# A change to a kernel

A Trainium2 kernel in Tile. Each change is traced through the code before it is run; then its result is given, and at the end why.

## The reference

~~~python
import numpy as np
import jax
import jax.numpy as jnp
def _softmax(x, axis=-1):
    return jax.nn.softmax(x, axis=axis)
def _gelu(x):
    return jax.nn.gelu(x, approximate=True)
def _silu(x):
    return jax.nn.silu(x)
def _sigmoid(x):
    return jax.nn.sigmoid(x)
def _layernorm(x, axis=-1, eps=1e-05):
    m = jnp.mean(x, axis=axis, keepdims=True)
    v = jnp.var(x, axis=axis, keepdims=True)
    return (x - m) / jnp.sqrt(v + eps)
def _scatter_add(tgt, idx, src, axis=0):
    return tgt.at[idx].add(src)
def _segment_sum(src, seg, n):
    return jax.ops.segment_sum(src, seg, n)
kernel_name = 'mk_gnn_preln_d1_gnn_r8_884bc8'
def setup_inputs(seed: int=0):
    np.random.seed(seed)
    _w = jnp.asarray
    def _rec_inputs():
        import jax
        import jax.numpy as jnp
        _gk = jax.random.key(seed)
        x = -0.000202 + 1 * jax.random.normal(jax.random.fold_in(_gk, 1), (12500, 128), jnp.float32)
        src = jax.random.randint(jax.random.fold_in(_gk, 2), (400000,), 0, 12500, jnp.int32)
        dst = jnp.minimum((12500 * jax.random.uniform(jax.random.fold_in(_gk, 3), (400000,)) ** 2.0).astype(jnp.int32), 99999)
        _o = jnp.argsort(dst, stable=True)
        src = src[_o]
        dst = dst[_o]
        edge_attr_32 = 0.000196303 + 1.00016 * jax.random.normal(jax.random.fold_in(_gk, 13), (400000, 32), jnp.float32)
        edge_weight1 = jax.random.uniform(jax.random.fold_in(_gk, 14), (400000, 1), jnp.float32, 0.0, 1)
        node_vec1 = jax.random.uniform(jax.random.fold_in(_gk, 15), (12500, 1), jnp.float32, 0.0, 1)
        return (x, src, dst, edge_attr_32, edge_weight1, node_vec1)
    x, src, dst, edge_attr_32, edge_weight1, node_vec1 = _rec_inputs()
    def _L0_gnn_setup():
        import jax, jax.numpy as jnp
        import numpy as np
        N, E = (6250, 100000)
        C, A_ALL, RAD_IN, FC1, FC2 = (128, 256, 32, 64, 64)
        H, AH, VH = (8, 16, 16)
        def _radial_mlp(x, w1, b1, w2, b2, w3, b3):
            x = jax.nn.silu(x @ w1 + b1)
            x = jax.nn.silu(x @ w2 + b2)
            return x @ w3 + b3
        def _smooth_leaky_relu(x, a=0.2):
            return 0.5 * (1.0 + a) * x + 0.5 * (1.0 - a) * x * (2.0 * jax.nn.sigmoid(x) - 1.0)
        def _segment_softmax(scores, seg, num_segments):
            m = jax.ops.segment_max(scores, seg, num_segments=num_segments)
            m = jnp.where(jnp.isfinite(m), m, 0.0)
            e = jnp.exp(scores - m[seg])
            s = jax.ops.segment_sum(e, seg, num_segments=num_segments)
            return e / (s[seg] + 1e-16)
        key = jax.random.key(seed)
        ks = jax.random.split(key, 16)
        def g(k, shape):
            scale = 1.0 / np.sqrt(shape[0])
            return jax.random.normal(k, shape, dtype=jnp.float32) * scale
        return {'node_input': jax.random.normal(ks[0], (N, C), dtype=jnp.float32), 'node_attr': jnp.ones((N, 1), jnp.float32), 'edge_attr': jax.random.uniform(ks[1], (E, 1), dtype=jnp.float32), 'edge_scalars': jax.random.normal(ks[2], (E, RAD_IN), dtype=jnp.float32), 'edge_src': jax.random.randint(ks[3], (E,), 0, N, dtype=jnp.int32), 'edge_dst': jax.random.randint(ks[4], (E,), 0, N, dtype=jnp.int32), 'batch': jnp.zeros((N,), jnp.int32), 'w_src': g(ks[5], (C, C)), 'b_src': jnp.zeros((C,), jnp.float32), 'w_dst': g(ks[6], (C, C)), 'fc_w1': g(ks[7], (RAD_IN, FC1)), 'fc_b1': jnp.zeros((FC1,), jnp.float32), 'fc_w2': g(ks[8], (FC1, FC2)), 'fc_b2': jnp.zeros((FC2,), jnp.float32), 'fc_w3': g(ks[9], (FC2, C)), 'fc_b3': jnp.zeros((C,), jnp.float32), 'w_sep': g(ks[10], (C, A_ALL)), 'b_sep': jnp.zeros((A_ALL,), jnp.float32), 'alpha_dot': jax.random.normal(ks[11], (1, H, AH), dtype=jnp.float32) * np.sqrt(2.0 / (H * AH)), 'w_proj': g(ks[12], (H * VH, C)), 'b_proj': jnp.zeros((C,), jnp.float32)}
    _L0_gnn_all = _L0_gnn_setup()
    _L0_gnn_in = {k: v for k, v in _L0_gnn_all.items() if k in ('w_src', 'b_src', 'w_dst', 'fc_w1', 'fc_b1', 'fc_w2', 'fc_b2', 'fc_w3', 'fc_b3', 'w_sep', 'b_sep', 'alpha_dot', 'w_proj', 'b_proj')}
    del _L0_gnn_all
    return {'x': x, 'src': src, 'dst': dst, 'edge_attr_32': edge_attr_32, 'edge_weight1': edge_weight1, 'node_vec1': node_vec1, 'L0_gnn_w_src': _L0_gnn_in['w_src'], 'L0_gnn_b_src': _L0_gnn_in['b_src'], 'L0_gnn_w_dst': _L0_gnn_in['w_dst'], 'L0_gnn_fc_w1': _L0_gnn_in['fc_w1'], 'L0_gnn_fc_b1': _L0_gnn_in['fc_b1'], 'L0_gnn_fc_w2': _L0_gnn_in['fc_w2'], 'L0_gnn_fc_b2': _L0_gnn_in['fc_b2'], 'L0_gnn_fc_w3': _L0_gnn_in['fc_w3'], 'L0_gnn_fc_b3': _L0_gnn_in['fc_b3'], 'L0_gnn_w_sep': _L0_gnn_in['w_sep'], 'L0_gnn_b_sep': _L0_gnn_in['b_sep'], 'L0_gnn_alpha_dot': _L0_gnn_in['alpha_dot'], 'L0_gnn_w_proj': _L0_gnn_in['w_proj'], 'L0_gnn_b_proj': _L0_gnn_in['b_proj']}
def reference(x, src, dst, edge_attr_32, edge_weight1, node_vec1, L0_gnn_w_src, L0_gnn_b_src, L0_gnn_w_dst, L0_gnn_fc_w1, L0_gnn_fc_b1, L0_gnn_fc_w2, L0_gnn_fc_b2, L0_gnn_fc_w3, L0_gnn_fc_b3, L0_gnn_w_sep, L0_gnn_b_sep, L0_gnn_alpha_dot, L0_gnn_w_proj, L0_gnn_b_proj):
    import jax
    import jax.numpy as jnp
    def _L0_gnn_ref(node_input, node_attr, edge_attr, edge_scalars, edge_src, edge_dst, batch, w_src, b_src, w_dst, fc_w1, fc_b1, fc_w2, fc_b2, fc_w3, fc_b3, w_sep, b_sep, alpha_dot, w_proj, b_proj):
        import jax, jax.numpy as jnp
        import numpy as np
        N, E = (6250, 100000)
        C, A_ALL, RAD_IN, FC1, FC2 = (128, 256, 32, 64, 64)
        H, AH, VH = (8, 16, 16)
        def _radial_mlp(x, w1, b1, w2, b2, w3, b3):
            x = jax.nn.silu(x @ w1 + b1)
            x = jax.nn.silu(x @ w2 + b2)
            return x @ w3 + b3
        def _smooth_leaky_relu(x, a=0.2):
            return 0.5 * (1.0 + a) * x + 0.5 * (1.0 - a) * x * (2.0 * jax.nn.sigmoid(x) - 1.0)
        def _segment_softmax(scores, seg, num_segments):
            m = jax.ops.segment_max(scores, seg, num_segments=num_segments)
            m = jnp.where(jnp.isfinite(m), m, 0.0)
            e = jnp.exp(scores - m[seg])
            s = jax.ops.segment_sum(e, seg, num_segments=num_segments)
            return e / (s[seg] + 1e-16)
        n_nodes = node_input.shape[0]
        n_edges = edge_src.shape[0]
        msg_src = node_input @ w_src + b_src
        msg_dst = node_input @ w_dst
        message = msg_src[edge_src] + msg_dst[edge_dst]
        rad_w = _radial_mlp(edge_scalars, fc_w1, fc_b1, fc_w2, fc_b2, fc_w3, fc_b3)
        message = message * edge_attr * rad_w
        message = message @ w_sep + b_sep
        msg_h = message.reshape(n_edges, H, AH + VH)
        alpha = _smooth_leaky_relu(msg_h[:, :, :AH])
        value = msg_h[:, :, AH:]
        score = jnp.einsum('ehk,ahk->eh', alpha, alpha_dot)
        att = _segment_softmax(score, edge_dst, n_nodes)[..., None]
        out = jax.ops.segment_sum(value * att, edge_dst, num_segments=n_nodes)
        out = out.reshape(n_nodes, H * VH)
        return out @ w_proj + b_proj
    batch0 = jnp.zeros((12500,), jnp.int32)
    h = jnp.maximum(_layernorm(x, axis=-1), 0.0)
    x = x + _L0_gnn_ref(h, node_vec1, edge_weight1, edge_attr_32, src, dst, batch0, L0_gnn_w_src, L0_gnn_b_src, L0_gnn_w_dst, L0_gnn_fc_w1, L0_gnn_fc_b1, L0_gnn_fc_w2, L0_gnn_fc_b2, L0_gnn_fc_w3, L0_gnn_fc_b3, L0_gnn_w_sep, L0_gnn_b_sep, L0_gnn_alpha_dot, L0_gnn_w_proj, L0_gnn_b_proj)
    return x
_drawn_inputs = setup_inputs
def setup_inputs(seed=0):
    import zlib
    import numpy as np
    out = dict(_drawn_inputs(seed))
    spreads = {'L0_gnn_b_src': (0.0, 0.8),
     'L0_gnn_fc_b1': (0.0, 0.8),
     'L0_gnn_fc_b2': (0.0, 0.304),
     'L0_gnn_fc_b3': (0.0, 0.1),
     'L0_gnn_b_sep': (0.0, 0.1),
     'L0_gnn_b_proj': (0.0, 0.1)}
    factors = {'L0_gnn_alpha_dot': 8.0}
    for name, (base, spread) in spreads.items():
        noise = np.random.default_rng([zlib.crc32(name.encode()), seed]).standard_normal(out[name].shape)
        drawn = base * np.exp(spread * noise) if base else spread * noise
        out[name] = jnp.asarray(drawn.astype(out[name].dtype))
    for name, factor in factors.items():
        out[name] = (out[name] * factor).astype(out[name].dtype)
    return out
~~~

## The kernel

This version passes the check below. Parts that the changes do not touch are left out, as marked.

~~~python
from contextlib import ExitStack
import numpy as np
import concourse.bass as bass
import concourse.tile as tile
from concourse import mybir
from concourse.bass import ds
from concourse.masks import make_identity
from concourse._compat import with_exitstack
F32 = mybir.dt.float32
BF16 = mybir.dt.bfloat16
I32 = mybir.dt.int32
AF = mybir.ActivationFunctionType
ALU = mybir.AluOpType
AX = mybir.AxisListType
PSUM = bass.MemoryType.PSUM
DRAM = bass.MemoryType.DRAM
P = 128
C = 128
H = 8
RAD = 32
BANK = 512
FC = 64
ROW = C + H
# ... lines 24 to 27 left out
TPI = 125
SORT_T = 25
CH = 4
GRP = 16
T = 128
TS = 4
SEC = T * TS
W = 64
PR = 2 * SEC
MP = 8
MQ = 2 * MP
LAG = 13
@with_exitstack
def gnn_kernel(ctx: ExitStack, tc: tile.TileContext, a: dict, out: bass.AP):
    nc = tc.nc
    x, src, dst = a["x"], a["src"], a["dst"]
    ea, ew = a["edge_attr_32"], a["edge_weight1"]
    N, E = x.shape[0], src.shape[0]
    NB = -(-N // P)
    NT = E // P
    RC = E // RP
# ... lines 49 to 54 stand in the diff
    const = ctx.enter_context(tc.tile_pool(name="const", bufs=1))
    t_src = dram.tile([N, C], F32, name="t_src")
    t_dst = dram.tile([N + W, C], F32, name="t_dst")
    agg = dram.tile([N + W, ROW], F32, name="agg")
    xb = dram.tile([N, C], F32, name="xb")
    win = dram.tile([NS * W, ROW], F32, name="win")
    obs_d = dram.tile([2 * NS, ROW], F32, name="obs_d")
    ends_d = dram.tile([1, 2 * NS + 2], I32, name="ends_d")
    max_d = dram.tile([H, 2 * NS], F32, name="max_d")
    sc_d = [dram.tile([MP // 2, P, SEC], F32, name=f"sc_d{i}") for i in range(2)]
    dstp = dram.tile([E + 2, 1], I32, name="dstp")
    same = dram.tile([1, NX + 1], BF16, name="same")
    src_s = dram.tile([E, 1], I32, name="src_s")
    ew_s = dram.tile([E, 1], F32, name="ew_s")
    ea_s = dram.tile([E, RAD], F32, name="ea_s")
    NF = N // P
    tail = N - NF * P
    assert NB == NF + 1
    XG = 14
    groups = [(t, min(t + XG, NF)) for t in range(0, NF, XG)]
    x_v = x[0:NF * P, :].rearrange("(p t) c -> p t c", t=NF)
    xb_v = xb[0:NF * P, :].rearrange("(p t) c -> p t c", t=NF)
    quads = [(t, min(t + 4, NB)) for t in range(0, NB, 4)]
    Q = len(quads)
    def rows(t):
        return P if t < NF else tail
    def blocks(t0, t1):
        return [(P, t0, min(t1, NF))] * (t0 < NF) + [(tail, NF, NB)] * (t1 > NF)
    ident = const.tile([P, P], F32, name="ident")
    make_identity(nc, ident)
# ... lines 85 to 90 left out
    bad = const.tile([1, 1], I32, name="bad")
# ... lines 92 to 98 left out
    nc.vector.tensor_scalar(part8, part, float(H), None, op0=ALU.mult)
# ... lines 100 to 104 left out
    nc.vector.scalar_tensor_tensor(spread, below, float(H), above, op0=ALU.is_lt, op1=ALU.mult)
    zc = 5
    assert N % RP == 0 and N // RP % zc == 0
    z = const.tile([RP, zc * ROW], F32, name="z")
    nc.gpsimd.memset(z, 0.0)
    base = const.tile([1, 2, NP], I32, name="base")
    def zero(i):
        av = agg[0:N, :].rearrange("(p t) c -> p (t c)", p=RP)
        nc.sync.dma_start(out=av[:, i * zc * ROW:(i + 1) * zc * ROW], in_=z)
        if i == 0:
            nc.sync.dma_start(out=agg[N:N + W, :], in_=z[:W, 0:ROW])
    NZ = N // RP // zc
    def mark():
        with tc.tile_pool(name="mark", bufs=1) as mp:
            cur = mp.tile([RP, RC], I32, name="cur")
            prev = mp.tile([RP, RC], I32, name="prev")
# ... lines 121 to 126 left out
    with tc.tile_pool(name="node", bufs=2) as np_, tc.tile_pool(name="node1", bufs=1) as n1, \
            tc.tile_pool(name="node_ps", bufs=2, space=PSUM) as nps, tc.manual_schedule():
        x_all = n1.tile([P, NB, C], F32, name="x_all")
        w_nodes = n1.tile([P, 2, C], F32, name="w_nodes")
        nc.scalar.dma_start(out=w_nodes[:, 0, :], in_=a["w_src"])
        nc.scalar.dma_start(out=w_nodes[:, 1, :], in_=a["w_dst"])
        for t0, t1 in groups:
            nc.sync.dma_start(out=x_all[:, t0:t1, :], in_=x_v[:, t0:t1, :])
        nc.vector.memset(x_all[:, NF, :], 0.0)
        nc.sync.dma_start(out=x_all[:tail, NF, :], in_=x[NF * P:, :])
# ... lines 137 to 139 left out
        w3b = const.tile([P, C], F32, name="w3b")
        b12 = const.tile([P, 2], F32, name="b12")
        CC = E // P
        ones_b = n1.tile([P, 1], BF16, name="ones_b")
        nc.vector.memset(ones_b, 1.0)
        cur = n1.tile([P, CC + 1], I32, name="cur")
# ... lines 146 to 151 stand in the diff
            ("fc_w2", [FC, FC]), ("fc_b2", [FC, 1]), ("fc_w3", [FC, C]), ("fc_b3", [C, 1]), ("w_a", [C, C]),
            ("b_a", [C, 1]), ("w_v", [C, C]), ("w_proj", [C, C]), ("b_proj", [P, C]), ("b_v", [C, 1]))}
        b_n, dot, heads, w1, b1, w2, b2, w3, b3, w_a, b_a, w_v, w_proj, b_out, b_v = wt.values()
        def load_targets():
            nc.sync.dma_start(out=cur[:, 1:CC + 1], in_=dst.rearrange("(p c) -> p c", p=P))
# ... lines 157 to 162 stand in the diff
                    at.tensor, at.offset, [[34 * SEC // 2, h], [SEC, 17], [SEC - 1, 2]]))
                at = dst[h * 17 * SEC:h * 17 * SEC + 1]
                nc.sync.dma_start(out=ends[h:NH, 0:16, :], in_=bass.AP(
                    at.tensor, at.offset, [[1, 1], [SEC, 16], [SEC - 1, 2]]))
                at = dst[(NS - 1) * SEC:(NS - 1) * SEC + 1]
                nc.sync.dma_start(out=ends[h:NH, 16, :], in_=bass.AP(
                    at.tensor, at.offset, [[1, 1], [E - 1 - (NS - 1) * SEC, 2]]))
        def weights_list():
            pairs = []
            for name, t in wt.items():
# ... lines 173 to 175 left out
                elif name == "b_proj":
                    ap = ap.to_broadcast([P, C])
                pairs.append((t, ap))
            for f in range(2):
# ... lines 180 to 182 left out
                s = slice(f * FC, (f + 1) * FC)
# ... lines 184 to 187 left out
        mv = n1.tile([P, NB, 3], F32, name="mv")
        assert NB % 2 == 0
        rstd = n1.tile([P, NB], F32, name="rstd")
        shift = n1.tile([P, NB], F32, name="shift")
        hs, mds = {}, {}
        def stats(t0, t1):
            for t in range(t0, t1, 2):
                nc.vector.bn_stats(mv[:, t:t + 2, :].rearrange("p u v -> p (u v)"),
                                   x_all[:, t:t + 2, :].rearrange("p u c -> p c u"))
        def scales(t0, t1):
            s = slice(t0, t1)
# ... lines 199 to 202 left out
        def norm(i):
            t0, t1 = quads[i]
# ... lines 205 to 213 left out
        def turn(i):
            t0, t1 = quads[i]
            h = hs.pop(i)
            pt = nps.tile([P, 4, P], F32, name="pt")
            for t in range(t0, t1):
                n = rows(t)
                nc.tensor.transpose(pt[:, t - t0, :n], h[:n, t - t0, :], ident[:n, :n])
            w = (t1 - t0 - 1) * P + rows(t1 - 1)
            nc.vector.tensor_scalar(x_all[:, t0:t1, :].rearrange("p u n -> p (u n)")[:, :w],
                                    pt.rearrange("p u n -> p (u n)")[:, :w], 0.0, None, op0=ALU.max)
        def products(i, k):
            t0, t1 = quads[i]
# ... lines 226 to 233 left out
            for n, u0, u1 in blocks(t0, t1):
                nc.scalar.copy(ms[:n, u + u0 - t0:u + u1 - t0, :], pm[:n, u0 - t0:u1 - t0])
            if k and i % 2 == 0 and i + 1 < Q:
                return
            table = (t_src, t_dst)[k]
            tv = table[0:NF * P, :].rearrange("(p t) c -> p t c", t=NF)
            t0 -= u
            f1 = min(t1, NF)
            if t0 < f1:
                nc.sync.dma_start(out=tv[:, t0:f1, :], in_=ms[:, 0:f1 - t0, :])
            if t1 > NF:
                nc.sync.dma_start(out=table[NF * P:N, :], in_=ms[:tail, NF - t0, :])
        idx0 = const.tile([P, P], I32, name="idx0")
        def first():
            ri = n1.tile([P, P], I32, name="ri")
            nc.sync.dma_start(out=ri, in_=src.rearrange("(t p) -> t p", p=P)[0:P, :])
            rows_0 = n1.tile([P, P], F32, name="rows_0")
            nc.vector.tensor_copy(rows_0, ri)
            pt = nps.tile([P, P], F32, name="tot", bufs=1)
            nc.tensor.transpose(pt, rows_0, ident)
            nc.vector.tensor_copy(idx0, pt)
        gt = n1.tile([P, CC], BF16, name="gt")
# ... lines 256 to 258 left out
        def fits():
            cnt = n1.tile([P, 1], F32, name="cnt")
            nc.vector.memset(cnt, 0.0)
            span = n1.tile([NH, 17], F32, name="span")
            nc.vector.tensor_sub(span, ends[:, :, 1], ends[:, :, 0])
            nc.vector.tensor_scalar(span, span, float(W - 1), None, op0=ALU.is_ge)
            nc.vector.tensor_reduce(cnt[:NH, :], span, AX.X, ALU.add)
            tot = nps.tile([1, BANK], F32, name="tot", bufs=1)
            for o in range(0, CC, BANK):
                w = min(BANK, CC - o)
                nc.tensor.matmul(tot[:, :w], ones_b, gt[:, o:o + w], start=(o == 0), stop=False,
                                 skip_group_check=True)
# ... lines 271 to 277 stand in the diff
            nc.vector.memset(none, -1)
            nc.sync.dma_start(out=ends_d[:, 0:1], in_=none[:, 0:1])
            nc.sync.dma_start(out=ends_d[:, 2 * NS + 1:2 * NS + 2], in_=none[:, 1:2])
            nc.sync.dma_start(out=t_dst[N:N + W, :], in_=z[:W, 0:C])
            nc.sync.dma_start(out=eb.rearrange("p s i -> p (s i)"),
                              in_=ends_d[0:1, 1:2 * NS + 1].to_broadcast([P, 2 * NS]))
        NE = 2 * NS
        NC = -(-NE // P)
        ids = const.tile([P, NC], I32, name="ids")
        def places():
            to = n1.tile([NC, 2, P], I32, name="to")
            nc.vector.memset(to, -1)
            for j in range(2):
                nc.sync.dma_start(out=to[0:NC - 1, j, :], in_=ends_d[:, 1 + j:1 + j + (NC - 1) * P]
                                  .rearrange("o (g p) -> (o g) p", p=P))
                nc.sync.dma_start(out=to[NC - 1:NC, j, 0:NE - (NC - 1) * P],
                                  in_=ends_d[:, 1 + j + (NC - 1) * P:1 + j + NE])
            on = n1.tile([NC, P], F32, name="on")
            nc.vector.tensor_tensor(on, to[:, 0, :], to[:, 1, :], op=ALU.is_equal)
            nc.vector.scalar_tensor_tensor(on, on, SKIP, to[:, 0, :], op0=ALU.mult, op1=ALU.add)
            pt = nps.tile([P, NC], F32, name="pb", bufs=1)
            nc.tensor.transpose(pt, on, ident[:NC, :NC])
            nc.vector.tensor_copy(ids, pt)
# ... lines 301 to 303 left out
        tgt = const.tile([P, NP], F32, name="tgt")
        far = const.tile([P, NS], BF16, name="far")
        bare = const.tile([P, ROW], F32, name="bare")
        nc.vector.memset(bare, 0.0)
        def cuts():
            nc.vector.tensor_scalar(w_score, heads, dot, 0.8, op0=ALU.mult, op1=ALU.mult)
            nc.vector.memset(w_s, 0.0)
            nc.vector.tensor_copy(w_s[:, 0:H], w_score[:, 0:C:C // H])
            bvb = n1.tile([C, P], F32, name="bvb")
            nc.vector.tensor_copy(bvb, b_v.to_broadcast([C, P]))
            pv = nps.tile([P, 4, P], F32, name="pt")
# ... lines 315 to 379 left out
    def edges(src_r, ew_r, ea_t, key):
        dst_r = dstp[1:E + 1, :].rearrange("(t p) o -> t (p o)", p=P)
        nxt_r = dstp[2:E + 2, :].rearrange("(t p) o -> t (p o)", p=P)
        group = f"scatter_{key}"
        with tc.tile_pool(name=f"idx_{key}", bufs=1) as ip, \
                tc.tile_pool(name=f"ld_{key}", bufs=3) as lp, \
                tc.tile_pool(name=f"gt_{key}", bufs=6) as gp, \
                tc.tile_pool(name=f"sb_{key}", bufs=2) as sp, \
                tc.tile_pool(name=f"ps_{key}", bufs=2, space=PSUM) as pp, \
                tc.For_i(0, NT // TPI, 1, name=f"edges_{key}") as it:
            rows = ip.tile([TPI, 4, P], F32, name="rows")
# ... lines 391 to 408 left out
            def loads(g):
                t0, n = g * GRP, min(GRP, TPI - g * GRP)
                e_t = lp.tile([P, GRP, RAD], F32, name="e_t")
# ... lines 412 to 418 left out
            def gather(c):
                t0, n = chunks[c]
                gs = gp.tile([P, CH, C], F32, name="gs")
# ... lines 422 to 429 left out
            def front(c):
                t0, n = chunks[c]
                w = n * P
                e_t, _ = loaded[t0 // GRP]
                gs, gd = gathered.pop(c)
# ... lines 435 to 458 left out
                p3 = pp.tile([C, CH * P], F32, name="mlp")
# ... lines 460 to 464 left out
                pa = pp.tile([C, CH * P], F32, name="msg")
# ... lines 466 to 474 left out
            def scores(c):
# ... lines 476 to 478 left out
                _, s_t = loaded[t0 // GRP]
# ... lines 480 to 483 left out
                if c:
                    last, lw = states[c - 1][0], chunks[c - 1][1] * P
# ... lines 486 to 498 left out
            def sums(c):
# ... lines 500 to 502 left out
                V = pp.tile([C, CH * P], F32, name="sv")
# ... lines 504 to 506 left out
                if c:
                    last, lw = states[c - 1][0], chunks[c - 1][1] * P
# ... lines 509 to 517 left out
            def send(c):
# ... lines 519 to 530 left out
                for j in range(n):
                    st = nc.gpsimd.indirect_dma_start(
# ... lines 533 to 537 left out
            NC = len(chunks)
# ... lines 539 to 562 left out
    def sort():
# ... lines 564 to 567 left out
        T = SORT_T
        with tc.tile_pool(name="so1", bufs=1) as k1, tc.tile_pool(name="so2", bufs=2) as k2, \
                tc.tile_pool(name="so_ps", bufs=1, space=PSUM) as kp:
# ... lines 571 to 582 left out
            def columns(it, more):
# ... lines 584 to 588 left out
                rows = k2.tile([T, 5, P], F32, name="rows")
# ... lines 590 to 623 left out
            low = kp.tile([P, NB], F32, name="pg")
            nc.tensor.matmul(low, above, place, start=True, stop=True)
            nc.vector.tensor_add(place, low, exc)
            with tc.For_i(0, NT // T, 1, name="place") as it:
# ... lines 628 to 630 left out
                e_t = k2.tile([P, T, RAD], F32, name="e_t")
                nc.sync.dma_start(out=e_t, in_=ea_t[:, ds(it * T, T), :])
                for t in range(T):
                    lo, hi = digits(cols, t)
                    lp = kp.tile([P, P], F32, name="lp")
# ... lines 636 to 662 left out
    def windows():
# ... lines 664 to 668 left out
        with tc.tile_pool(name="ps", bufs=1, space=PSUM) as pp, \
                tc.manual_schedule(), ExitStack() as held, ExitStack() as work:
            lp = held.enter_context(tc.tile_pool(name="ld", bufs=2, side="right"))
            sp = work.enter_context(tc.tile_pool(name="wk2", bufs=2))
# ... lines 673 to 675 left out
            eTs, h1s, h2s, ohT, m3, mr, mTs, als, S_all, sms, Ps, Pem, pvx, ohs, accs, xs, Ms, pms, p3s, rads, rel, locs, made = (
# ... lines 677 to 693 left out
            def prep_make(u):
                ri, rb = made[u]
                rows = lp.tile([P, P], F32, name="rows", bufs=1)
# ... lines 697 to 702 left out
            def prep_turn(u):
                rows = made.pop(u)
                pt = half
# ... lines 706 to 714 left out
                e_g[k] = lp.tile([T, 2, TS * RAD], F32, name="e_t", bufs=4)
# ... lines 716 to 757 left out
            def gather(k, f):
                gs = lp.tile([P, TS, C], F32, name=f"gs{f}", bufs=3)
# ... lines 760 to 769 left out
                pe = pp.tile([P, 2, T], F32, name="m1")
# ... lines 771 to 775 left out
                p1 = [pp.tile([P, 2 * T], F32, name="m1"), half[:, 0:2 * T]]
# ... lines 777 to 785 left out
                p2 = pp.tile([P, 2, BANK], F32, name="p3")
# ... lines 787 to 802 left out
                p3s[k] = pp.tile([C, 2, BANK], F32, name="p3")
# ... lines 804 to 806 left out
            def radial(k):
                p3 = p3s.pop(k)
# ... lines 809 to 814 left out
            def sources(k, f):
                pms[k, f] = pp.tile([C, SEC], F32, name=f"pm{f}")
                gs = gath.pop((k, f))
# ... lines 818 to 833 left out
            def alphas(k, f):
                pa = pp.tile([C, SEC], F32, name="pa")
# ... lines 836 to 845 left out
                ps = pp.tile([P, SEC], F32, name="m1")
# ... lines 847 to 877 left out
            def spread_marks(m, o):
                pt = pp.tile([P, SEC], F32, name="m1")
# ... lines 880 to 889 left out
            def softmax_exp(m):
# ... lines 891 to 894 left out
                with nc.allow_non_contiguous_dma(reason="the maxima at the sections' ends"):
                    n = min(MQ, NS - m * MQ)
                    whole = MQ if n == MQ else n - 1
# ... lines 898 to 903 left out
            def softmax_T(m, i):
                pt = half[:T, :].rearrange("p (t q) -> p t q", t=TS // 2)
# ... lines 906 to 911 left out
            def weights(c):
                pvx[c] = sp.tile([T, 2, TS, ROW], F32, name="pvx", bufs=3)
                q = c % MP * 2
                for f in range(2):
                    nc.scalar.copy(pvx[c][:, f, :, C:ROW], Pem[c // MP][:, :, q + f, :])
            def one_hot(c):
                loc = locs[c // 16]
                ohs[c] = sp.tile([T, 8, W], F32, name="oh", bufs=2)
                t0 = c % 16 * 8
                nc.vector.tensor_tensor(
                    ohs[c][:, :, 0:W - 1], lane[:T, 0:W - 1].unsqueeze(1).to_broadcast([T, 8, W - 1]),
                    loc[:, t0:t0 + 8].unsqueeze(2).to_broadcast([T, 8, W - 1]), op=ALU.is_equal)
                nc.vector.tensor_tensor(
                    ohs[c][:, :, W - 1].rearrange("p (f t) -> p f t", f=2),
                    loc[:, t0:t0 + 8].rearrange("p (f t) -> p f t", f=2),
                    far[:T, 2 * c:2 * c + 2].unsqueeze(2).to_broadcast([T, 2, TS]), op=ALU.is_equal)
            def values(c, f):
                V = pp.tile([T, TS, C], F32, name="V") if c < NP - LAG else \
                    pp.tile([T, TS, C], F32, name=f"pm{f}")
                n = tiles(c, f)
                for t in range(n):
                    o = f * SEC + t * T
                    nc.tensor.matmul(V[:, t, :], mTs[c][:, o:o + T], w_v, start=True, stop=True)
                q = c % MP * 2 + f
                nc.vector.tensor_mul(
                    pvx[c][:, f, 0:n, 0:C].rearrange("p t (h k) -> p t h k", h=H),
                    V[:, 0:n, :].rearrange("p t (h k) -> p t h k", h=H),
                    Pem[c // MP][:, 0:n, q, :].unsqueeze(3).to_broadcast([T, n, H, C // H]))
            def sums(c):
                acc = half[:, 0:ROW]
                for t in range(TS):
                    for f in range(2):
                        n = tiles(c, f)
                        if t < n:
                            nc.tensor.matmul(acc[f * W:(f + 1) * W, :], ohs[c][:, f * TS + t, :],
                                             pvx[c][:, f, t, :], start=(t == 0), stop=(t == n - 1),
                                             skip_group_check=True)
                ob = sp.tile([P, ROW], F32, name="ob", bufs=3)
                nc.vector.tensor_add(ob, acc, bare)
# ... lines 951 to 961 stand in the diff
                    o = quads[i][0]
                    nc.sync.dma_start(out=xs[i][:n, t0 - o:t1 - o, :],
                                      in_=x_v[:, t0:t1, :] if n == P else x[NF * P:N, :].unsqueeze(1))
            def add_x(i):
                t = xs.pop(i)
                for n, t0, t1 in blocks(*quads[i]):
                    u = t[:n, t0 - quads[i][0]:t1 - quads[i][0], :]
                    for j in range(t1 - t0):
                        nc.vector.tensor_add(u[:, j, :], u[:, j, :], b_out[:n])
                    nc.sync.dma_start(out=xb_v[:, t0:t1, :] if n == P else xb[NF * P:N, :].unsqueeze(1), in_=u)
            LAST_M = (NP - 1) // MP
            rows_w = win.rearrange("(s w) c -> s w c", w=W)
            nodes, differ, cuts, mxs, ups, des, rrs, tots = ({} for _ in range(8))
            SB = P // 4
            LATE = SB + LAG + 2
            def width(g):
                return min(P, NE - g * P)
            def small():
                return half.rearrange("p (k q) -> p k q", k=2)
            def block_load(g):
                w, e0 = width(g), g * P
                nodes[g] = sp.tile([P, P + 2], I32, name="node", bufs=1)
                nc.sync.dma_start(out=nodes[g][:, 0:w + 2], in_=ends_d[0:1, e0:e0 + w + 2].to_broadcast([P, w + 2]))
                mxs[g] = sp.tile([P, P], F32, name="mx", bufs=2)
                at = max_d[0:1, e0:e0 + 1]
                nc.sync.dma_start(out=mxs[g][:, 0:w], in_=bass.AP(
                    at.tensor, at.offset, [[NE, H], [0, C // H], [1, w]]))
            def block_rows(g):
                q = width(g) // 2
                s = g * (P // 2)
                rrs[g] = sp.tile([P, ROW], F32, name="rr", bufs=1)
                for i in range(2):
                    nc.sync.dma_start(out=rrs[g][i * q:(i + 1) * q, :], in_=rows_w[s:s + q, i * (W - 1), :])
            def block_maxima(g):
                w, node = width(g), nodes.pop(g)
# ... lines 997 to 1007 left out
            def block_factors(g):
# ... lines 1009 to 1015 left out
                nc.vector.tensor_mul(mx[:, 1:w:2], mx[:, 1:w:2], differ.pop(g)[:, 1:w:2])
            def block_columns(g):
                w, rr = width(g), rrs.pop(g)
                rx = sp.tile([P, C], F32, name="rx", bufs=1)
                nc.scalar.copy(rx[:w].rearrange("p (h k) -> p h k", h=H),
                               rr[:w, C:ROW].unsqueeze(2).to_broadcast([w, H, C // H]))
                pt = small()
                nc.tensor.transpose(pt[:, 0, 0:w], rr[:w, 0:C], ident[:w, :w])
                nc.tensor.transpose(pt[:, 1, 0:w], rx[:w, :], ident[:w, :w])
                mx = mxs.pop(g)
                tots[g] = [sp.tile([P, P], F32, name=n, bufs=2) for n in ("rn", "rd")]
                for k, r in enumerate(tots[g]):
                    nc.vector.tensor_mul(r[:, 0:w].rearrange("p (s i) -> p i s", i=2),
                                         pt[:, k, 0:w].rearrange("p (i s) -> p i s", i=2),
                                         mx[:, 0:w].rearrange("p (s i) -> p i s", i=2))
            def block_totals(g):
                w, de = width(g), des.pop(g)
                for k, r in enumerate(tots[g]):
                    nc.vector.tensor_tensor_scan(r[:, 0:w], de, r[:, 0:w],
                                                 tots[g - 1][k][:, P - 1:P] if g else 0.0, op0=ALU.mult, op1=ALU.add)
            def block_rows_out(g, ob):
                w = width(g)
                po = small().rearrange("p k q -> p (k q)")
                nc.tensor.transpose(po[:w, 0:C], tots[g][0][:, 0:w], ident)
                nc.tensor.matmul(po[:w, C:ROW], tots[g][1][:, 0:w], ident[:, 0:P:P // H], start=True, stop=True)
                nc.scalar.copy(ob[:w, :], po[:w, 0:ROW])
            def block_out(g):
                ob = sp.tile([P, ROW], F32, name="obk", bufs=1)
                block_rows_out(g, ob)
                nc.sync.dma_start(out=obs_d[g * P:(g + 1) * P, :], in_=ob)
            def scatter(g):
                w = width(g)
                st = nc.gpsimd.indirect_dma_start(
                    out=agg[0:N, :], in_=comb[g][:w, :], in_offset=None,
                    out_offset=bass.IndirectOffsetOnAxis(ap=ids[:w, g:g + 1], axis=0),
# ... lines 1051 to 1060 stand in the diff
            def has(k):
                return 0 <= k < NP
            prep[0] = idx0
            for k in range(2):
                load_e(k)
            def step(k):
                c = k - LAG
                if has(c - 2) and k <= NP:
# ... lines 1069 to 1082 left out
                if has(c - 2) and k <= NP:
# ... lines 1084 to 1094 left out
                if 0 <= i < Q and q == 0:
                    load_x(i)
                if 0 <= i < Q and q == 7:
                    add_x(i)
                if k % 16 == LAG - 1 and has(k - LAG + 1):
# ... lines 1100 to 1103 left out
                if k >= NP:
                    m, r = LAST_M + 1, k - NP + 1
# ... lines 1106 to 1120 left out
                if has(k + 2):
                    mlp1(k + 2)
                if has(k):
                    mlp3(k)
                if has(k + 1):
                    one_hot_T(k + 1)
                if has(k):
# ... lines 1128 to 1134 stand in the diff
                if has(c):
                    one_hot(c)
                if 0 <= k - 2 < NP - 1 and k % 2 == 1:
                    scores(k - 2)
                if k == NP:
                    alphas_sum(k - 1, 1, *alphas(k - 1, 1))
                    scores(k)
# ... lines 1142 to 1145 left out
                if has(k - 1) and k < NP:
# ... lines 1147 to 1157 left out
                if has(k - 1) and k < NP:
# ... lines 1159 to 1165 left out
                if has(k - MP):
                    if r == 2:
                        softmax_up(m - 1)
                    elif r == 3:
                        softmax_down(m - 1)
                        softmax_exp(m - 1)
# ... lines 1172 to 1187 stand in the diff
                2: lambda: block_factors(last - 1),
                5: lambda: block_load(last),
                6: lambda: block_maxima(last),
                7: lambda: (block_factors(last), block_rows(last - 1)),
# ... lines 1192 to 1197 stand in the diff
                step(k)
# ... lines 1199 to 1281 stand in the diff
    with fit.Else():
        for i in range(NZ):
            zero(i)
        with tc.tile_pool(name="none", bufs=1) as op:
            none = op.tile([1, 1], I32, name="none")
            nc.vector.memset(none, -1)
            nc.sync.dma_start(out=dstp[0:1, :], in_=none)
            nc.sync.dma_start(out=dstp[E + 1:E + 2, :], in_=none)
        with tc.tile_pool(name="bias", bufs=1) as op:
            bias = op.tile([RP, C], F32, name="bias")
            nc.sync.dma_start(out=bias, in_=a["b_src"].to_broadcast([RP, C]))
            td = op.tile([RP, N // RP, C], F32, name="td")
            tv = t_dst[0:N, :].rearrange("(p t) c -> p t c", p=RP)
            nc.sync.dma_start(out=td, in_=tv)
            nc.vector.tensor_tensor(td, td, bias.unsqueeze(1).to_broadcast([RP, N // RP, C]), op=ALU.add)
            nc.sync.dma_start(out=tv, in_=td)
            xt = op.tile([RP, N // RP, C], F32, name="xt")
            nc.sync.dma_start(out=xt, in_=x.rearrange("(p t) c -> p t c", p=RP))
            nc.vector.tensor_tensor(xt, xt, b_out[:RP].unsqueeze(1).to_broadcast([RP, N // RP, C]), op=ALU.add)
            nc.sync.dma_start(out=xb.rearrange("(p t) c -> p t c", p=RP), in_=xt)
        sort()
# ... lines 1303 to 1315 stand in the diff
    def rows(v):
        return np.ascontiguousarray(v)
    g = {k.removeprefix("L0_gnn_"): np.asarray(v) for k, v in inputs.items()}
    w_sep = g["w_sep"].reshape(C, H, 2, C // H)
    b_sep = g["b_sep"].reshape(H, 2, C // H)
    head = np.arange(C) // (C // H)
    given = {
        "x": g["x"], "src": g["src"], "dst": g["dst"],
# ... lines 1324 to 1332 left out
        "w_proj": g["w_proj"], "b_proj": g["b_proj"].reshape(1, C),
# ... lines 1334 to 1336 left out
    for name, v in given.items():
        arrays[f"in_{name}"] = rows(v)
# ... lines 1339 to 1343 left out
~~~

## The check

Each version is built for the chip and then run in the instruction-level simulator with its race detector on. The run must end, and the outputs must be finite and agree with the reference within bounds. A version can fail by a data race, a semaphore race, a deadlock, NaN or inf, wrong values, a read of memory that it has not written, or a refusal by the build. The simulator fills memory that was never written with NaN and refuses most reads of bytes that still belong to an earlier tile. Tile gives a tile its slot at its first write; tiles of one tag take their slots in the order in which the code first writes them, while other ready work may be reordered; a deadlock over slots is found when the kernel is built.

## Change 1, to the kernel above

~~~diff
--- before.py
+++ after.py
@@ -49,6 +49,9 @@
     NS = -(-E // SEC)
     NP = NS // 2
     NX = -(-NP // MP) * MP * PR
+    NU = 25
+    EARLY_1, EARLY = 20, 23
+    EARLY_S = [(-(-2 * NS // P) - i) * (P // 2) for i in (2, 1)]
     assert NT * P == E and RC * RP == E and NT % TPI == 0 and NT % SORT_T == 0
     assert NB <= P and N < SKIP and E % T == 0 and NS % 34 == 0 and NP % 2 == 1
     dram = ctx.enter_context(tc.tile_pool(name="dram", bufs=1, space=DRAM))
@@ -146,6 +149,7 @@
         nc.vector.memset(cur[0:1, 0:1], -1)
         NH = NS // 17
         ends = n1.tile([NH, 17, 2], I32, name="ends")
+        lim = n1.tile([1, 2], I32, name="lim")
         eb = n1.tile([P, NS, 2], I32, name="eb")
         wt = {name: const.tile(shape, F32, name="c_" + name) for name, shape in (
             ("b_src", [C, 1]), ("dot", [C, 1]), ("heads", [C, C]), ("fc_w1", [RAD, FC]), ("fc_b1", [FC, 1]),
@@ -157,6 +161,8 @@
             at = dst[CC - 1:CC]
             with nc.allow_non_contiguous_dma(reason="single targets"):
                 nc.sync.dma_start(out=cur[1:P, 0:1], in_=bass.AP(at.tensor, at.offset, [[CC, P - 1], [1, 1]]))
+                for i, s in enumerate(EARLY_S):
+                    nc.sync.dma_start(out=lim[:, i:i + 1], in_=dst[s * SEC:s * SEC + 1].unsqueeze(1))
                 at = dst[0:1]
                 h = NH - 1
                 nc.sync.dma_start(out=ends[0:h], in_=bass.AP(
@@ -271,7 +277,11 @@
             nc.tensor.matmul(tot[:, 0:1], cnt, ones[:, 0:1], start=False, stop=True, skip_group_check=True)
             sum_ = n1.tile([1, 1], F32, name="sum_")
             nc.vector.tensor_reduce(sum_, tot, AX.X, ALU.add)
-            nc.vector.tensor_copy(bad, sum_)
+            low = n1.tile([1, 2], F32, name="low")
+            for i, u in enumerate((EARLY_1, EARLY)):
+                nc.vector.tensor_scalar(low[:, i:i + 1], lim[:, i:i + 1], float(u * (N // NU)), None, op0=ALU.is_lt)
+            nc.vector.tensor_add(sum_, low[:, 0:1], sum_)
+            nc.vector.tensor_add(bad, low[:, 1:2], sum_)
             nc.sync.dma_start(out=ends_d[:, 1:2 * NS + 1].rearrange("o (p c) -> (o p) c", p=NH),
                               in_=ends.rearrange("p s i -> p (s i)"))
             none = n1.tile([1, 2], I32, name="none")
@@ -951,11 +961,21 @@
                 accs[c] = ob
             def store_win(c):
                 nc.sync.dma_start(out=win[c * P:(c + 1) * P, :], in_=accs[c])
+            def order(ins, s, whole=False):
+                i = 1 if s < EARLY_S[0] else 2 if s < EARLY_S[1] else 3
+                for j in (1, 2):
+                    if j < i:
+                        tc.declare_no_dep(ins, group=f"early_{j}", reason="its rows follow those of the earlier sections")
+                    if i <= j:
+                        tc.declare_no_dep(ins, group=f"later_{j}", reason="its rows precede those of the later sections")
+                if whole and i < 3:
+                    tc.add_to_no_dep_group(f"early_{i}", ins)
+                if i > 1:
+                    tc.add_to_no_dep_group(f"later_{i - 1}", ins)
             def store(c, f):
                 at = nc.sync.value_load(base[0:1, f, c:c + 1])
                 st = nc.sync.dma_start(out=agg[ds(at, W - 1), :], in_=accs[c][f * W:(f + 1) * W - 1, :])
-                if 2 * c + 1 >= (NC - 1) * (P // 2):
-                    tc.declare_no_dep(st.ins, group="combined", reason="its rows follow those of the blocks")
+                order(st.ins, 2 * c)
             def load_x(i):
                 xs[i] = lp.tile([P, 4, C], F32, name="xs", bufs=1)
                 for n, t0, t1 in blocks(*quads[i]):
@@ -1051,10 +1071,8 @@
                     bounds_check=N - 1, oob_is_err=False)
                 tc.declare_no_dep(st.ins, group="combined", reason="each node's row is written once")
                 tc.add_to_no_dep_group("combined", st.ins)
+                order(st.ins, g * (P // 2), True)
             comb = {}
-            def combined(g):
-                comb[g] = tail_pool.tile([P, ROW], F32, name="comb", bufs=2)
-                return comb[g]
             stages = {0: lambda g: (block_load(g), block_rows(g)), 2: block_maxima, 4: block_factors,
                       5: block_columns, 6: block_totals, 8: block_out}
             assert LAST_M * MP == (NC - 1) * SB and NP - LAST_M * MP < MP and LATE + (NC - 3) * SB + 8 < NP
@@ -1128,7 +1146,9 @@
                     radial(k)
                 if has(c - 1):
                     sums(c - 1)
-                    if k >= NP:
+                    if k == NP + LAG:
+                        last_rows_2()
+                    elif k >= NP:
                         store_win(c - 1)
                         store(c - 1, 0)
                         store(c - 1, 1)
@@ -1172,16 +1192,41 @@
                 j, o = divmod(k - LATE, SB)
                 if 0 <= j < NC - 2 and o in stages:
                     stages[o](j)
+            def bring(j):
+                g0, g1 = 3 * j, min(3 * j + 3, NC - 2)
+                t = lp.tile([P, 3, ROW], F32, name="e_t", bufs=4)
+                nc.sync.dma_start(out=t[:, 0:g1 - g0, :],
+                                  in_=obs_d[g0 * P:g1 * P, :].rearrange("(g p) c -> p g c", p=P))
+                for g in range(g0, g1):
+                    comb[g] = t[:, g - g0, :]
+            assert NC - 2 <= 12
             for k in range(-5, NP):
                 step(k)
+                if 0 <= k - (NP - 6) < 4:
+                    bring(k - (NP - 6))
+                if k == NP - 3:
+                    for g in range(NC - 2):
+                        scatter(g)
             held.close()
-            tail_pool = held.enter_context(tc.tile_pool(name="fin1", bufs=1, side="right"))
-            x_fin = tail_pool.tile([P, NB, C], F32, name="x_fin")
-            x_loads = load_xb(x_fin)
+            fin = held.enter_context(tc.tile_pool(name="fin", bufs=2, side="right"))
             last = NC - 1
+            un = Units(fin, 8, 9, lambda u: pp.tile([P, 4, P], F32, name=("V", "pa")[u % 2]),
+                       lambda u: pp.tile([P, 4, C], F32, name=("p3", "m1")[u % 2]))
             def out_rows(g):
-                block_rows_out(g, combined(g))
+                comb[g] = fin.tile([P, ROW], F32, name="comb")
+                block_rows_out(g, comb[g])
                 scatter(g)
+            def last_rows():
+                q, s = width(last) // 2, last * (P // 2)
+                rrs[last] = sp.tile([P, ROW], F32, name="rr", bufs=1)
+                for i in range(2):
+                    nc.sync.dma_start(out=rrs[last][i * q:(i + 1) * q - 2, :],
+                                      in_=rows_w[s:s + q - 2, i * (W - 1), :])
+            def last_rows_2():
+                q = width(last) // 2
+                for i in range(2):
+                    nc.sync.dma_start(out=rrs[last][(i + 1) * q - 2:(i + 1) * q, :],
+                                      in_=accs[NP - 1][i * (W - 1):i * (W - 1) + W + 1:W, :])
             jobs = {
                 0: lambda: block_load(last - 1),
                 1: lambda: block_maxima(last - 1),
@@ -1192,6 +1237,7 @@
                 8: lambda: block_columns(last - 1),
                 9: lambda: block_totals(last - 1),
                 10: lambda: out_rows(last - 1),
+                11: last_rows,
             }
             assert SB * (NC - 1) + LAG + 1 == NP + 7
             for k in range(NP, NP + LAG + 1):
@@ -1199,83 +1245,83 @@
                 j = k - NP
                 if j in jobs:
                     jobs[j]()
-                if 0 <= j - 2 < NC - 2:
-                    nc.sync.dma_start(out=combined(j - 2), in_=obs_d[(j - 2) * P:(j - 1) * P, :])
-                    scatter(j - 2)
-                if j >= 3:
-                    next(x_loads, None)
-            for _ in x_loads:
-                pass
-            block_rows(last)
+                if j == 0:
+                    un.load_x(0, 3)
+                    for u in range(7):
+                        un.load_g(u)
+                if j == 1:
+                    un.quotients(0)
+                    un.quotients(1)
+                    un.turn(0)
+                if j >= 2:
+                    un.run(1 + j % 2, EARLY)
+            un.run(1, EARLY)
             block_columns(last)
+            un.run(1, EARLY)
             block_totals(last)
             out_rows(last)
+            un.run(NU, EARLY)
             work.close()
-            with tc.tile_pool(name="fin", bufs=3) as fp:
-                final(fp, x_fin, lambda i: pp.tile([P, 4, P], F32, name=("pm0", "pm1", "V")[i % 3]),
-                      lambda i: pp.tile([P, 4, C], F32, name=("p3", "pa", "m1")[i % 3]))
-    XQ = 12
-    out_v = out[0:NF * P, :].rearrange("(p t) c -> p t c", t=NF)
-    agg_v = agg[0:NF * P, :].rearrange("(p t) c -> p t c", t=NF)
-    def load_xb(x_fin):
-        for t0, t1 in groups:
-            nc.scalar.dma_start(out=x_fin[:, t0:t1, :], in_=xb_v[:, t0:t1, :])
-            yield
-        nc.scalar.dma_start(out=x_fin[:tail, NF, :], in_=xb[NF * P:N, :])
-        yield
-    def final(fp, x_fin, turned, product):
-        starts = list(range(0, NB, XQ))
-        gs, qs, qTs = {}, {}, {}
-        def load_g(i):
-            gs[i] = fp.tile([P, XQ, ROW], F32, name="g", bufs=len(starts))
-            for n, t0, t1 in blocks(starts[i], min(starts[i] + XQ, NB)):
-                o = starts[i]
-                nc.sync.dma_start(out=gs[i][:n, t0 - o:t1 - o, :],
-                                  in_=agg_v[:, t0:t1, :] if n == P else agg[NF * P:N, :].unsqueeze(1))
-        def quotients(i):
-            r = fp.tile([P, XQ, H], F32, name="r")
-            qs[i] = fp.tile([P, XQ, C], F32, name="q")
-            g = gs.pop(i)
-            for n, t0, t1 in blocks(starts[i], min(starts[i] + XQ, NB)):
-                s = slice(t0 - starts[i], t1 - starts[i])
-                m = t1 - t0
-                nc.vector.tensor_scalar(r[:n, s, :], g[:n, s, C:ROW], 1e-16, None, op0=ALU.add)
-                nc.vector.reciprocal(r[:n, s, :], r[:n, s, :])
-                nc.vector.tensor_mul(
-                    qs[i][:n, s, :].rearrange("p t (h k) -> p (t h) k", h=H),
-                    g[:n, s, 0:C].rearrange("p t (h k) -> p t h k", h=H),
-                    r[:n, s, :].unsqueeze(3).to_broadcast([n, m, H, C // H]))
-        def turn(i):
-            t0, t1 = quads[i]
-            q, o = qs[t0 // XQ], t0 // XQ * XQ
-            pt = turned(i)
-            for t in range(t0, t1):
-                n = rows(t)
-                nc.tensor.transpose(pt[:, t - t0, :n], q[:n, t - o, :], ident[:n, :n])
-            w = (t1 - t0 - 1) * P + rows(t1 - 1)
-            qTs[i] = fp.tile([P, 4, P], F32, name="qT")
-            nc.scalar.copy(qTs[i].rearrange("p u n -> p (u n)")[:, :w], pt.rearrange("p u n -> p (u n)")[:, :w])
-        def finish(i):
-            t0, t1 = quads[i]
-            qT = qTs.pop(i)
-            py = product(i)
-            for t in range(t0, t1):
-                n = rows(t)
-                nc.tensor.matmul(py[:n, t - t0, :], qT[:, t - t0, :n], w_proj, start=True, stop=True)
-            for n, u0, u1 in blocks(t0, t1):
-                y = x_fin[:n, u0:u1, :]
-                nc.vector.tensor_add(y, py[:n, u0 - t0:u1 - t0, :], y)
-                nc.sync.dma_start(out=out_v[:, u0:u1, :] if n == P else out[NF * P:N, :].unsqueeze(1), in_=y)
-        for i in range(len(starts)):
-            load_g(i)
-        quotients(0)
-        turn(0)
-        for i in range(Q):
-            if i % 3 == 1 and i // 3 + 1 < len(starts):
-                quotients(i // 3 + 1)
-            if i + 1 < Q:
-                turn(i + 1)
-            finish(i)
+            un.run(NU, NU)
+    UP, UT = 125, 4
+    UN = UP * UT
+    assert N % UN == 0 and NU == N // UN
+    class Units:
+        def __init__(self, pool, nx, ng, turned, product):
+            self.pool, self.nx, self.ng, self.turned, self.product = pool, nx, ng, turned, product
+            self.x, self.g, self.qT = {}, {}, {}
+            self.nq = self.nt = self.nf = self.ng_ = 0
+        def view(self, t, u):
+            return t[u * UN:(u + 1) * UN, :].rearrange("(p t) c -> p t c", t=UT)
+        def load_x(self, u0, u1):
+            for u in range(u0, min(u1, NU)):
+                self.x[u] = self.pool.tile([UP, UT, C], F32, name="xu", bufs=self.nx)
+                nc.sync.dma_start(out=self.x[u], in_=self.view(xb, u))
+        def load_g(self, u):
+            self.g[u] = self.pool.tile([UP, UT, ROW], F32, name="g", bufs=self.ng)
+            eng = nc.scalar if u < EARLY else nc.sync
+            self.ng_ = u + 1
+            ld = eng.dma_start(out=self.g[u], in_=self.view(agg, u))
+            if u < EARLY_1:
+                tc.declare_no_dep(ld.ins, group="later_1", reason="their nodes follow those of the early units")
+            if u < EARLY:
+                tc.declare_no_dep(ld.ins, group="later_2", reason="their nodes follow those of the early units")
+                tc.add_to_no_dep_group("early_1" if u < EARLY_1 else "early_2", ld.ins)
+        def quotients(self, u):
+            g = self.g[u]
+            r = self.pool.tile([UP, UT, H], F32, name="r")
+            nc.vector.tensor_scalar(r, g[:, :, C:ROW], 1e-16, None, op0=ALU.add)
+            nc.vector.reciprocal(r, r)
+            q = g[:, :, 0:C].rearrange("p t (h k) -> p t h k", h=H)
+            nc.vector.tensor_mul(q, q, r.unsqueeze(3).to_broadcast([UP, UT, H, C // H]))
+            self.nq = u + 1
+        def turn(self, u):
+            g, pt = self.g.pop(u), self.turned(u)
+            for t in range(UT):
+                nc.tensor.transpose(pt[:, t, :UP], g[:, t, 0:C], ident[:UP, :UP])
+            self.qT[u] = self.pool.tile([P, UT, UP], F32, name="qT")
+            nc.scalar.copy(self.qT[u], pt[:, :, :UP])
+            self.nt = u + 1
+        def finish(self, u):
+            qT, py, y = self.qT.pop(u), self.product(u), self.x.pop(u)
+            for t in range(UT):
+                nc.tensor.matmul(py[:UP, t, :], qT[:, t, :], w_proj, start=True, stop=True)
+            nc.vector.tensor_add(y, py[:UP], y)
+            nc.sync.dma_start(out=self.view(out, u), in_=y)
+            self.nf = u + 1
+        def run(self, n, end):
+            for _ in range(n):
+                if self.nf >= end:
+                    return
+                u = self.nf
+                while self.ng_ < min(u + 8, end):
+                    self.load_g(self.ng_)
+                while self.nq < min(u + 3, end):
+                    self.quotients(self.nq)
+                while self.nt < min(u + 2, end):
+                    self.turn(self.nt)
+                self.finish(u)
+                self.load_x(u + 3, u + 4)
     unfit = nc.values_load(bad[0:1, 0:1], min_val=0, max_val=2 * E)
     with tc.If(unfit == 0) as fit:
         windows()
@@ -1303,13 +1349,12 @@
         mark()
         edges(src_s.rearrange("(t p) o -> t (p o)", p=P), ew_s.rearrange("(t p) o -> t (p o)", p=P),
               ea_s.rearrange("(t p) c -> p t c", p=P), "b")
-        with tc.tile_pool(name="fin_b", bufs=3) as fp, tc.tile_pool(name="fin1_b", bufs=1) as f1, \
-                tc.tile_pool(name="fin_ps", bufs=2, space=PSUM) as fps, tc.manual_schedule():
-            x_fin = f1.tile([P, NB, C], F32, name="x_fin")
-            for _ in load_xb(x_fin):
-                pass
-            final(fp, x_fin, lambda i: fps.tile([P, 4, P], F32, name="pt"),
-                  lambda i: fps.tile([P, 4, C], F32, name="py"))
+        with tc.tile_pool(name="fin_b", bufs=3) as fp, tc.tile_pool(name="fin_ps", bufs=2, space=PSUM) as fps, \
+                tc.manual_schedule():
+            un = Units(fp, 10, 10, lambda u: fps.tile([P, 4, P], F32, name="pt"),
+                       lambda u: fps.tile([P, 4, C], F32, name="py"))
+            un.load_x(0, 3)
+            un.run(NU, NU)
 def kernel(**inputs):
     import concourse.bacc as _bacc
     from concourse.bass_utils import run_bass_kernel_spmd as _run
~~~

### Trace

1. Hunks in order.
 - Constants `NU = 25`, `EARLY_1, EARLY = 20, 23`, `EARLY_S`.
 - A new tile `lim`, and two 4-byte loads of `dst` into it.
 - `fits` adds two `is_lt` flags into `bad`.
 - A new `order` puts `scatter` into the no-dependency groups early_1/2, and `store` and `scatter` into later_1/2.
 - In `step`, the condition over `store_win`/`store` is split by `k == NP + LAG`.
 - `bring` uses tag `e_t` in `lp`; scatters 0 to NC-3 move to k = NP-3.
 - The pool `fin` replaces `fin1`; `last_rows` and `last_rows_2` replace `block_rows(last)`.
 - `final` becomes `Units` (tags `xu`, `g`, `r`, `qT`; PSUM tags V, pa, p3, m1), in the Else branch too.

2. Numbers: N = 12500, E = 400000, SEC = 512, NS = 782, NP = 391, NC = ceil(1564/128) = 13, SB = 32, LAG = 13, LATE = 47. `SB * (NC - 1) + LAG + 1` = 398 = NP + 7, as asserted. `EARLY_S` = [704, 768].

3. Does the new guard send this data to Else? Target number e of the sorted `dst` is about 12500·(e/400000)². At e = 360448 that is about 10150, against 20·500 = 10000. At e = 393216 it is about 12079, against 11500. Both flags are 0. The compares and adds run on VectorE on one SBUF partition; `lim` gets both columns before use if `load_targets` precedes `fits`, whose calls are left out. Closed on the guard's arithmetic.

4. Do the dropped orders hide overlapping rows? Units 0 to 19 read agg rows below 10000. Sections from 704 on start at about 10150, if `base` holds a section's first node (its fill is left out). A node shared by the ends of sections 703 and 704 is turned into SKIP for the earlier end by `nc.vector.scalar_tensor_tensor(on, on, SKIP, ...)`, so scatter 10 does not write it. Stores are not in the early groups, and those below 704 are in no group, so the orders of store 704 after 703, and of scatters 0 to 10 after stores below 704, are not declared away. Scatter 11 is issued at j = 10. `run(1 + j % 2)` gives nf = 13 after j = 10, with loads up to unit 19; load 20 comes at j = 11. Closed by those counts.

5. `bring`: the last `block_out(10)` is at k = 47 + 320 + 8 = 375, before k = 385. `bring(0..3)` covers groups 0..10, and the scatters follow `bring(3)` at k = 388. A row of 3·136·4 = 1632 B replaces 1024 B in four slots, 2432 B more; the total cannot be formed. `fin` is 16384 + 19584 + 256 + about 4000 + 1088 B, less than the old `x_fin` (50176 B) plus comb.

6. Do the `Units` slots cycle? At `run` with u = nf, load u+7 takes the slot of u-2 among 9, already turned. qT has two slots, for u and u+1. `load_x(u+3)` takes the slot of u-5 among 8. The PSUM tiles are emptied within `turn` and `finish`. In the tail `values` uses pm0/pm1, because c ≥ NP - LAG = 378. The transpose takes [125, 128] with `ident[:125, :125]`; the product is [125, 128] per t, within one bank. `tensor_mul` on [125, 4, 8, 16] has one partition dimension and three free ones, the form `values` also writes. No cycle appears.

7. Tail stores: `c = k - LAG`, and the stored window is c-1 = k - 14.
 - k = 391 (j = 0): window 377.
 - k = 402 (j = 11): window 388.
 - k = 403 (j = 12): window 389.
 - k = 404 (j = 13): `k == NP + LAG`, so `last_rows_2()` runs and the `elif` is skipped.

8. Is window 390 stored elsewhere? The hunk shows `store_win(c - 1)`, `store(c - 1, 0)` and `store(c - 1, 1)` all under the `elif`. The other place for stores that the printed conditions suggest is under `if has(c - 2) and k <= NP`, which reaches c-2 = 376 at most. `last_rows_2` copies four rows of `accs[NP - 1]` into `rrs[last]` and writes nothing to agg. So the agg rows of sections 780 and 781 are never stored from their own windows. The scatter gives only the two end nodes of each section. Section 779 starts near node 12428 and its store covers 63 rows, to about 12490, with zeros beyond its own nodes. Interior rows from about 12461 to 12490 then hold zeros in place of sums, and most rows from 12491 to 12498 hold no write in the printed lines of this path. `zero(i)` is printed only in the Else branch; whether lines left out also zero agg is not visible. `load_g(24)` reads rows 12000 to 12499. This is a fault on every schedule: lost sums at least.

9. Does `last_rows` read finished rows? It is job 11, run after `step(402)`. width(12) = 1564 - 1536 = 28, q = 14, s = 768. It reads `rows_w[s:s + q - 2, i * (W - 1), :]`, sections 768 to 779, that is windows 384 to 389. By step 7 only windows up to 388 have been stored then; `store_win(389)` comes in `step(403)`. The load precedes the only write of win rows 389·128 to 389·128+127. A dependency tracker that follows program order makes the later store wait for this read (WAR); it cannot supply the missing data.

10. Where do those bytes go? `win` is a DRAM tile, and its bytes belong to no earlier tile; each window has its own rows, and no printed line writes these earlier. They are filled with NaN. Rows 10, 11 and 24, 25 of `rrs[12]` (sections 778 and 779, both ends) become NaN. `block_columns(last)` copies the denominators on ScalarE and transposes both by the identity on TensorE, then multiplies on VectorE; `block_totals(last)` scans along them, and `scatter(12)` writes the results to agg. So NaN reaches compute instructions before the last units load.

11. `last_rows_2` itself: for i = 0 rows 0 and 64 of accs[390], for i = 1 rows 63 and 127, into rr rows 12, 13 and 26, 27. The step is on dim 0 alone, which the Trainium skill requires for SBUF access. The indices agree with the window layout, so this closes.

12. Else path: `fin_b` holds 10·2048 + 10·2176 B plus small tiles, near the old `x_fin`; it is not taken.

13. Ranking. Step 9 is certain on every schedule and is met first: a load from win rows one step before their store, giving NaN in the last block's sums. Step 8 follows, with lost sums. The cause of step 9 is a never-written read, but since such memory is filled with NaN rather than refused, the expected report is a NaN on the way, with the never-written read as the nearest alternative.

Verdict before the run: it produces NaN or inf (chance of passing: 4 in 100).

### Result

The version produced NaN or inf.

~~~text
NonfiniteError: win_64 has 272 nan elements, 16.666666666666664%
~~~

## Trying a fix

Step 9: the message's 272 NaNs are two 136-column rows of the 1632 elements in `last_rows`' [12, 136] read, sections 778 and 779. Job 12 follows `store_win(389)`. Step 8's skipped `agg` stores of window 390 are mended too; only its `win` store is replaceable.

~~~diff
--- before.py
+++ after.py
@@ -1151,4 +1151,5 @@
                     elif k >= NP:
                         store_win(c - 1)
+                    if k >= NP:
                         store(c - 1, 0)
                         store(c - 1, 1)
@@ -1238,5 +1239,5 @@
                 9: lambda: block_totals(last - 1),
                 10: lambda: out_rows(last - 1),
-                11: last_rows,
+                12: last_rows,
             }
             assert SB * (NC - 1) + LAG + 1 == NP + 7
~~~

Job 12 runs after `step(403)`, so all twelve rows at each end are stored before the load, and `rrs[last]` still exists when `step(404)` calls `last_rows_2`. Sections 780 and 781 reach `agg` again, ahead of scatter 12, with which their order is kept. No tile is added. The remaining risk is a race or wrong value in the no-dependency groups or `Units`, which the NaN stopped short of testing. Chance of passing: 77 in 100.

The patched version passed the check.

The pass confirms the load's new place: moving `last_rows` to job 12 cures the NaN and keeps the split of the change; the patched version was not run on a chip. "Step 8's skipped `agg` stores" and "reach `agg` again" guess at left-out lines, which may also store window 390; the first hunk would then repeat that write. The load comes one job later than in the change and the skipped `agg` stores are put back; the rest of the change stays.

## Why change 1 failed

Tile orders accesses to the same rows as the code writes them, so a read issued before the only store of its rows can hold that store back but cannot receive its data. Before the change, `block_rows(last)` stood after the whole loop, behind every `store_win`.

A chip would be harmed too: the load would fetch whatever `win` held before, and those sums would reach `agg` through `scatter(last)` (not run).

The trace in hindsight. The forecast was right, and step 9 decided it. Step 8's "a fault on every schedule" is not borne out by any run: the failing version stopped at the earlier NaN, and the patched version carries the restored stores together with the moved load. Whether left-out lines supply the interior rows of sections 780 and 781, or their loss stays within the check's bounds, cannot be told from what is printed.

Step 10 carries the NaN on to TensorE and VectorE, but the message names `win_64` itself, the source of the load, so the report came at the load and not at a compute instruction. The message on `win` shows that the guard of step 3 let this input into `windows()`, and the pass agrees with the conclusions of steps 4 to 6 for this input in the simulator; steps 3 and 4 also leaned on left-out calls and the fill of `base`.

To carry over. When a load of rows through DRAM is moved into a numbered job of a software pipeline, compute the last window stored by that step and compare it with the highest window the load reads.
